# A change to a kernel

A Trainium2 kernel in raw Bass. Each change is traced through the code before it is run; then its result is given, and at the end why.

## The inputs

From the reference program:

~~~python
kernel_name = 'mk_gnn_preln_d2_gnn_r8_5d7da8'
~~~

The reference program's inputs, by name, type and shape:

~~~text
x: float32 [6250, 512]
src: int32 [100000]
dst: int32 [100000]
edge_attr_4: float32 [100000, 4]
edge_attr_8: float32 [100000, 8]
L0_gnn_W0: float32 [512, 512]
L0_gnn_b0: float32 [512]
L0_gnn_lw0: float32 [512, 512]
L0_gnn_lb0: float32 [512]
L0_gnn_g0: float32 [512]
L0_gnn_be0: float32 [512]
L0_gnn_W1: float32 [512, 512]
L0_gnn_b1: float32 [512]
L0_gnn_lw1: float32 [512, 512]
L0_gnn_lb1: float32 [512]
L0_gnn_g1: float32 [512]
L0_gnn_be1: float32 [512]
L0_gnn_pw: float32 [512, 512]
L0_gnn_pb: float32 [512]
L1_gnn_W_up0: float32 [128, 128]
L1_gnn_W_up1: float32 [128, 128]
L1_gnn_W_mlp1: float32 [8, 64]
L1_gnn_W_mlp2: float32 [64, 64]
L1_gnn_W_mlp3: float32 [64, 64]
L1_gnn_W_mlp4: float32 [64, 512]
L1_gnn_W_out0: float32 [256, 128]
L1_gnn_W_out1: float32 [256, 128]
~~~

## The kernel

This version passes the check below. Parts that the changes do not touch are left out, as marked.

~~~python
from contextlib import ExitStack
import concourse.bass as bass
from concourse import mybir
P = 128
N, D, E = 6250, 512, 100000
NW = (N + P - 1) // P
NPAD = NW * P
TAIL = N - (NW - 1) * P
NT = 784
NG = NT // 2
NB = 8
NK = 6
PADW = 8
# ... lines 14 to 20 stand in the diff
RB = 8
EPS = 1e-5
SILU_2MOM = 1.679177
AVG = 10.0
ALU = mybir.AluOpType
ACT = mybir.ActivationFunctionType
F32 = mybir.dt.float32
BF16 = mybir.dt.bfloat16
F16 = mybir.dt.float16
I32 = mybir.dt.int32
X = mybir.AxisListType.X
def build(nc, a, out):
    with ExitStack() as ctx:
        def sb(name, shape, dt=F32):
            return ctx.enter_context(nc.sbuf_tensor(name, shape, dt))
        def sem(name):
            return ctx.enter_context(nc.semaphore(name))
        def dram(name, shape, dt=F32):
            return nc.dram_tensor(name, shape, dt).ap()
        hid_d = dram("hid_d", (NG, P, P))
        tab_d = [dram("tab0_d", (NPAD, 2 * D), F16), dram("tab1_d", (NPAD, 2 * D), F16)]
        r0_d = dram("r0_d", (NPAD, D))
        hl_d = [dram("hl0_d", (NPAD, D)), dram("hl1_d", (NPAD, D))]
        x1_d = dram("x1_d", (NPAD, D))
        up_d = dram("up_d", (NPAD, D))
        ext_d = dram("ext_d", (2, NG))
        rng_d = dram("rng_d", (NW, 2), I32)
        ps = ctx.enter_context(nc.psum_tensor("bank", [P, 8, D], F32))
        bank = [ps[:, i, :] for i in range(8)]
        src_i = sb("src_i", [P, NT + BT], I32)
        dst_f = sb("dst_f", [P, NT])
        y_t = sb("y_t", [P, NT * 4])
        ident = sb("ident", [P, P])
        iota = sb("iota", [P, P])
        iota_w = sb("iota_w", [P, P])
        iota_s = sb("iota_s", [P, P])
        zeros = sb("zeros", [P, D], BF16)
        eps = sb("eps", [P, 1])
        rdeg = sb("rdeg", [P, NW])
        dinv = sb("dinv", [P, NW])
        rng = sb("rng", [P, 2 * NW], I32)
        rngb = sb("rngb", [P, 2, NW + PADW], I32)
        apart = sb("apart", [P, NW])
        dup = sb("dup", [P, 2, NW])
        dse = sb("dse", [P, 2, NW])
        dsq = sb("dsq", [P, NW])
        bound = sb("bound", [P, 2, 8])
        dense_w = sb("dense_w", [P, 5, KC, D])
        W = {k: dense_w[:, i, :, :] for i, k in enumerate(("W0", "lw0", "W1", "lw1", "pw"))}
        wup = sb("wup", [P, 2, P])
        w1 = sb("w1", [2 * RB, P])
        w2 = sb("w2", [P, P])
        w3 = sb("w3", [P, P])
        w4 = sb("w4", [P, D])
        wo = sb("wo", [P, 4, P])
        bia = {k: sb("v_" + k, [P, D]) for k in ("b1", "lb1", "g1", "be1", "pb")}
# ... lines 77 to 86 left out
        dst_g = ring[0:NG // 4, 5 * NT:5 * NT + 1024].bitcast(I32)
# ... lines 88 to 90 left out
        ext = sb("ext", [NG // 4, 2, 4])
# ... lines 92 to 130 left out
        extb = tout[0:NW, :, :].rearrange("p b n -> p (b n)").bitcast(F32)[:, 0:2 * NG].rearrange("p (a g) -> p a g", a=2)
        asc, asc_i, rtmp, rtmp2 = (t[0:NW, 0:NG] for t in (xw, x1, uo, xs))
# ... lines 133 to 169 left out
        first = (0, NG // 8, NG // 4)
        def peeled(eng, stages):
            depth = max(d for d, _ in stages)
            for w in range(depth + 1):
                for d, f in stages:
                    if w - d >= 0:
                        f(w - d)
            with eng.Fori(depth + 1, NW) as w:
                for d, f in stages:
                    f(w - d)
            for w in range(NW, NW + depth):
                for d, f in stages:
                    if w - d < NW:
                        f(w - d)
        def tiles(eng, stages):
            depth = max(d for d, _ in stages)
            first = depth + depth % 2 + 2
# ... lines 187 to 190 left out
            for tile in range(first):
                at(tile)
            with eng.Fori(first // 2, NW // 2) as j:
# ... lines 194 to 198 left out
        def before(eng, sm, tile, back=2):
            if not isinstance(tile, int) or tile >= back:
                eng.wait_ge(sm, tile - (back - 1))
        def after(eng, sm, w, per=1):
            if isinstance(w, int):
# ... lines 204 to 207 left out
        def looped(eng, body, n):
            body(0)
            with eng.Fori(1, n) as i:
                body(i)
        def rows(t, w):
            return t[w * P:(w + 1) * P, :] if isinstance(w, int) else t[bass.ds(w * P, P), :]
        def col(t, w):
            return t[:, w:w + 1] if isinstance(w, int) else t[:, bass.ds(w, 1)]
        def packed(eng, k, w, bits, top, least):
            at = rngb[0:1, k, w:w + 1] if isinstance(w, int) else rngb[0:1, k, bass.ds(w, 1)]
            both = eng.value_load(at, min_val=0, max_val=(top << bits) + top)
            lo = eng.snap(both & ((1 << bits) - 1)).with_bounds(min_val=0, max_val=top - least)
            return lo, eng.snap(both >> bits).with_bounds(min_val=least, max_val=top)
        def window_range(eng, w):
            return packed(eng, 1, w, 9, NG, MINV)
        def block_range(eng, w):
            return packed(eng, 0, w, 8, NT // BT, 1)
        def pick(eng, sel, lo, hi, body):
            if hi - lo == 1:
                body(lo)
                return
            mid = (lo + hi) // 2
            with eng.If(sel < mid):
                pick(eng, sel, lo, mid, body)
            with eng.Else():
                pick(eng, sel, mid, hi, body)
        def over_windows(eng, window):
            window(0)
            with eng.Fori(1, NW - 1) as w:
                window(w)
            window(NW - 1)
        def over_sets(eng, window):
            window(0, 0)
            with eng.Fori(0, NW // 2 - 1) as j:
# ... lines 242 to 260 left out
        def sums(w, h):
            if isinstance(w, int):
# ... lines 263 to 270 left out
        def _(sp):
# ... lines 272 to 292 left out
            sp.dma_start(extb[:, :, :], ext_d.rearrange("(o a) g -> o a g", o=1).broadcast_to([NW, 2, NG])).then_inc(s_extld, 16)
            def load_x(tile, q, b):
                before(sp, n_h, tile)
                if isinstance(tile, int) and tile == NW - 1:
                    sp.dma_start(xin[0:TAIL, b, :], a["x"][N - TAIL:N, :]).then_inc(x_in[b], 16)
                else:
                    sp.dma_start(xin[:, b, :], rows(a["x"], tile)).then_inc(x_in[b], 16)
            def store_table(tile, q, b):
                sp.wait_ge(n_out, tile + 1)
                sp.dma_start(rows(tab_d[0], tile), tout[:, b, :]).then_inc(t_st[b], 16)
                sp.wait_ge(n_hl, tile + 1)
                sp.dma_start(rows(hl_d[0], tile), hl_out[b][:, :]).then_inc(hl_st[b], 16)
            sp.wait_ge(s_rcol, 1)
            sp.dma_start(rng_d, rcol_i[:, :]).then_inc(s_rst, 16)
            sp.wait_ge(s_rst, 16)
            sp.dma_start(rng[:, :], rng_d.rearrange("(o w) k -> o (w k)", o=1).broadcast_to([P, 2 * NW])).then_inc(s_rld, 16)
            tiles(sp, [(0, load_x), (8, store_table)])
            for b in range(2):
                sp.wait_ge(t_st[b], 16 * (NW // 2 + 1 - b))
                sp.wait_ge(hl_st[b], 16 * (NW // 2 + 1 - b))
            for L in range(2):
                S = G[L]
                def load_hl(w, S=S, L=L):
                    after(sp, S["y_read"], w)
                    sp.dma_start(hlw[:, :], rows(hl_d[L], w)).then_inc(S["hl_in"], 16)
                def store_r(w, S=S):
                    sp.wait_ge(S["relu_done"], w + 1)
                    sp.dma_start(rows(r0_d, w), r[:, :]).then_inc(S["r_stored"], 16)
                def store_tab(w, S=S):
                    sp.wait_ge(S["tab_ready"], w + 1)
                    sp.dma_start(rows(tab_d[1], w), tout[:, 0, :]).then_inc(S["tab_stored"], 16)
                def store_hl(w, S=S):
                    sp.wait_ge(S["hl_ready"], w + 1)
                    sp.dma_start(rows(hl_d[1], w), agg[:, :]).then_inc(S["hl_stored"], 16)
                def load_r0(w, S=S):
                    after(sp, S["xs_ready"], w)
                    sp.dma_start(r0w[:, :], rows(r0_d, w)).then_inc(S["r0_in"], 16)
                def load_x(w, S=S):
                    after(sp, S["x1_ready"], w)
                    if isinstance(w, int) and w == NW - 1:
                        sp.dma_start(xw[0:TAIL, :], a["x"][N - TAIL:N, :]).then_inc(S["x_in"], 16)
                    else:
                        sp.dma_start(xw[:, :], rows(a["x"], w)).then_inc(S["x_in"], 16)
                def store_x1(w, S=S):
                    sp.wait_ge(S["x1_ready"], w + 1)
                    sp.dma_start(rows(x1_d, w), x1[:, :]).then_inc(S["x1_stored"], 16)
                def store_up(w, S=S):
                    sp.wait_ge(S["up_ready"], w + 1)
                    sp.dma_start(rows(up_d, w), uo[:, :]).then_inc(S["up_stored"], 16)
                if L == 0:
                    peeled(sp, [(0, load_hl), (1, store_r), (3, store_tab), (3, store_hl)])
                    sp.wait_ge(S["r_stored"], 16 * NW)
                    sp.wait_ge(S["tab_stored"], 16 * NW)
                    sp.wait_ge(S["hl_stored"], 16 * NW)
                else:
                    peeled(sp, [(0, load_hl), (0, load_r0), (2, load_x), (3, store_x1), (4, store_up)])
                    sp.wait_ge(S["x1_stored"], 16 * NW)
                    sp.wait_ge(S["up_stored"], 16 * NW)
            sp.wait_ge(hid_out, 16 * (NG // 4))
            c = sp.alloc_register("sp_tp_count")
# ... lines 353 to 358 stand in the diff
                        sp.wait_ge(M["w_done"], n)
                        sp.reg_add(c, c, 1)
                        sp.dma_start(hid[:, b, :], hid_d[bass.ds(g, 1), :, :].rearrange("g p e -> p (g e)")).then_inc(
                            M["hid_in"][b], 16)
                    pick(sp, sp.snap(n % 2), 0, 2, load)
            def load_x1(w):
                after(sp, M["out_ready"], w)
                sp.dma_start(xw[:, :], rows(x1_d, w)).then_inc(M["x1_in"], 16)
            def store_out(w):
                sp.wait_ge(M["out_ready"], w + 1)
                if isinstance(w, int) and w == NW - 1:
                    sp.dma_start(out[N - TAIL:N, :], x1[0:TAIL, :]).then_inc(M["stored"], 16)
                else:
                    sp.dma_start(rows(out, w), x1[:, :]).then_inc(M["stored"], 16)
            peeled(sp, [(0, hidden), (2, store_out), (1, load_x1)])
            sp.wait_ge(M["stored"], 16 * NW)
        @block.gpsimd
        def _(g_):
            g_.iota(iota_i[:, :], [[1, P]], base=0, channel_multiplier=0).then_inc(s_cst, 1)
            g_.iota(pid_i[:, :], [[1, 1]], base=0, channel_multiplier=1).then_inc(s_cst, 1)
            g_.iota(asc_i[:, :], [[1, NG]], base=1, channel_multiplier=0).then_inc(s_cst, 1)
            g_.iota(wlo_i[:, :], [[1, 1]], base=0, channel_multiplier=P).then_inc(s_cst, 1)
            g_.memset(eps[:, :], EPS).then_inc(s_cst, 1)
            g_.memset(zeros[:, :], 0.0).then_inc(s_cst, 1)
            g_.memset(src_i[:, NT:], 0).then_inc(s_cst, 1)
            g_.memset(ones, 1.0).then_inc(s_cst, 1)
            g_.memset(w1[:, :], 0.0).then_inc(s_wz, 1)
            g_.memset(w2[:, :], 0.0).then_inc(s_wz, 1)
            g_.memset(w3[:, :], 0.0).then_inc(s_wz, 1)
            def affine(tile, q, b):
                g_.wait_ge(n_t, tile + 1)
                g_.tensor_tensor(tn[:, b, :], tn[:, b, :], bia["g0"][:, :], ALU.mult)
                g_.drain()
                before(g_, n_tr, tile)
                g_.tensor_tensor(t32[:, b, :], tn[:, b, :], bia["be0"][:, :], ALU.add).then_inc(n_g, 1)
            tiles(g_, [(0, affine)])
            def gathers(S, table, name, buffers, ring_v, idx_t):
                c = g_.alloc_register(f"pool_{name}_count")
                g_.reg_mov(c, 1)
                def body(w):
                    lo, hi = window_range(g_, w)
                    with g_.Fori(lo, hi) as g:
                        n = g_.snap(c)
                        landed = g_.snap((n + (buffers - 1 - LAG)) // buffers * 32)
                        g_.wait_ge(S["u_used"], n)
                        def gather(b):
                            g_.tensor_copy(idx_t[:, b, :], src_i[:, bass.ds(g * 2, 2)]).then_inc(S["idx_ready"], 1)
                            g_.wait_ge(S["idx_ready"], c)
                            g_.reg_add(c, c, 1)
                            for k in range(2):
                                g_.indirect_dma_start(ring_v[:, b, k, :], None, table,
                                                      bass.IndirectOffsetOnAxis(idx_t[:, b, k:k + 1], 0)).then_inc(S["got"][b], 16)
                            with g_.If(n > LAG):
                                g_.wait_ge(S["got"][(b - LAG) % buffers], landed)
                                g_.nop().then_inc(S["arrived"], 1)
                        pick(g_, g_.snap(n % buffers), 0, buffers, gather)
                peeled(g_, [(0, body)])
                total = g_.snap(c)
                for b in range(buffers):
                    g_.wait_ge(S["got"][b], g_.snap((total - 1 + (buffers - b) % buffers) // buffers * 32))
                g_.nop().then_inc(S["arrived"], LAG)
            def gathers_ahead(S, table, name):
                g, hi, w = (g_.alloc_register(f"pool_{name}_{k}") for k in ("block", "end", "next"))
                c = g_.alloc_register(f"pool_{name}_count")
                g_.reg_mov(c, 1)
                total = g_.value_load(rngb[0:1, 1, NW + PADW - 1:NW + PADW], min_val=NW, max_val=NW * (NT // BT))
                turns = g_.snap((total + (NK - 1)) // NK).with_bounds(min_val=2, max_val=NW * (NT // BT))
                lo_0, hi_0 = block_range(g_, 0)
                g_.reg_mov(g, lo_0)
                g_.reg_mov(hi, hi_0)
                g_.reg_mov(w, 1)
                g_.tensor_copy(idx_b[:, 1, :], src_i[:, bass.ds(g_.snap(lo_0 * BT), BT)]).then_inc(S["idx_ready"], 1)
                def advance():
                    at = g_.snap(w).with_bounds(min_val=1, max_val=NW + PADW - 2)
                    lo, end = packed(g_, 0, at, 8, NT // BT + 1, 1)
                    inside = g_.snap((g_.snap(g) + 1 - g_.snap(hi)) >> 31)
                    g_.reg_mov(g, lo + (g_.snap(g) + 1 - lo) * inside)
                    g_.reg_mov(hi, end + (g_.snap(hi) - end) * inside)
                    g_.reg_mov(w, g_.snap(w) + 1 - inside)
                    return g_.snap(g_.snap(g) * BT).with_bounds(min_val=0, max_val=NT)
                def gather(j, b):
# ... lines 440 to 450 left out
                    if not isinstance(j, int) or b > 0:
# ... lines 452 to 456 left out
                with g_.Fori(1, turns) as j:
# ... lines 458 to 475 left out
        def _(ac):
# ... lines 477 to 520 left out
            for L in range(2):
# ... lines 522 to 562 left out
                def act1(i):
                    ac.wait_ge(m1, i + 1)
                    if not isinstance(i, int) or i > 0:
                        ac.wait_ge(m2, i)
                    ac.activation(hA[:, 0, :], bank[4][:, :], ACT.Silu).then_inc(a1, 1)
                def act2(i):
                    ac.wait_ge(m2, i + 1)
                    if not isinstance(i, int) or i > 0:
                        ac.wait_ge(m3, i)
                    ac.activation(hB[:, 0, :], bank[5][:, :], ACT.Silu).then_inc(a2, 1)
                def act3(i):
                    ac.wait_ge(m3, i + 1)
                    to = hC[:, i % 2, :] if isinstance(i, int) else hC[:, bass.ds(i % 2, 1), :].rearrange("p b n -> p (b n)")
                    ac.activation(to, bank[6][:, :], ACT.Silu).then_inc(a3, 1)
                def load_ef(i):
                    if not isinstance(i, int) or i > 1:
                        ac.wait_ge(ef_in, i * 16)
                        ac.wait_ge(m1, i - 1)
                    to = ef[:, i % 2, :] if isinstance(i, int) else ef[:, bass.ds(i % 2, 1), :].rearrange("p b n -> p (b n)")
                    ac.dma_start(to, a["ef_t"][:, bass.ds(i * D, D)]).then_inc(ef_in, 16)
                def store_hid(i):
                    ac.wait_ge(a3, i + 1)
                    if not isinstance(i, int) or i > 0:
                        ac.wait_ge(hid_out, i * 16)
                    of = hC[:, i % 2, :] if isinstance(i, int) else hC[:, bass.ds(i % 2, 1), :].rearrange("p b n -> p (b n)")
# ... lines 588 to 590 left out
                ac.reg_mov(c, first[L] + 1)
                def radial(w, c=c, L=L):
                    lo, hi = block_range(ac, w)
                    with ac.Fori(lo, hi) as g:
                        n = ac.snap(c)
                        with ac.If(n < first[L + 1] - 3):
# ... lines 597 to 602 left out
                i = first[L]
# ... lines 604 to 614 left out
                if L == 0:
                    peeled(ac, [(1, relu_r), (3, high), (2, copy_at), (0, radial), (1, std), (1, scaled)])
                else:
                    peeled(ac, [(1, relu_r), (2, copy_xT), (4, copy_hT), (0, radial), (3, std), (3, relu_h), (4, up_out)])
                i = first[L + 1] - 1
                act3(i - 2)
                act2(i - 1)
                act1(i)
                store_hid(i - 2)
                act3(i - 1)
                act2(i)
                store_hid(i - 1)
                act3(i)
                store_hid(i)
            c = ac.alloc_register("act_tp_count")
            ac.reg_mov(c, 1)
            ac.wait_ge(hid_out, 16 * (NG // 4))
            ac.nop().then_inc(M["p2"], 1)
            lo_r, hi_r = ac.alloc_register("act_tp_lo"), ac.alloc_register("act_tp_hi")
            def weigh(g):
                n = ac.snap(c)
                u = ring_u[:, bass.ds(ac.snap(n % NU), 1), :, :].rearrange("p b k n -> p (b k) n")
                def pair(b):
                    ac.wait_ge(M["u_used"], n + (NU - 2))
                    ac.copy(yg[:, b, :], y_t[:, bass.ds(g * 8, 8)])
                    ac.drain()
                    ac.wait_ge(M["arrived"], n)
                    for k in range(2):
                        ins = ac.mul(q0[:, b, k, :], u[:, k, P:2 * P], yg[:, b, 4 * k + 1:4 * k + 2])
                    ins.then_inc(M["q0"], 1)
                    ac.wait_ge(M["t2"], n)
                    ac.wait_ge(M["seg_done"], n)
                    for k in range(2):
                        for m in range(3):
                            ac.mul(msg[:, b, k, 1, P + m * P:2 * P + m * P], t2[:, b, k, :],
                                   yg[:, b, 4 * k + 1 + m:4 * k + 2 + m])
                    for k in range(2):
                        ins = ac.mul(oh0[:, b, k, :], oh[:, b, k, :], yg[:, b, 4 * k:4 * k + 1])
                    ins.then_inc(M["p2"], 1)
                    ac.reg_add(c, c, 1)
                pick(ac, ac.snap(n % 2), 0, 2, pair)
            def next_range(w):
                lo, hi = window_range(ac, w)
                ac.reg_mov(lo_r, lo)
                ac.reg_mov(hi_r, hi)
            def keep_a(w, behind=0):
                ac.wait_ge(M["seg_done"], ac.snap(c) + (1 - behind))
                after(ac, M["turned"], w)
                ac.copy(mA[:, :], sums(w, 0)).then_inc(M["mA"], 1)
            def copy_mT(w):
                times = ac.snap(turned_r)
                after(ac, M["o_done"], w)
                ac.wait_ge(M["turned"], times)
                ac.reg_add(turned_r, turned_r, 1)
                ac.copy(mT[:, 0:4, :], sums(w, 0).rearrange("p (c n) -> p c n", c=4)).then_inc(M["mT_a"], 1)
            def window(w):
                lo, hi = ac.snap(lo_r), ac.snap(hi_r)
                if not isinstance(w, int) or w > 0:
# ... lines 673 to 682 stand in the diff
                    weigh(g)
            turned_r = ac.alloc_register("act_tp_turned")
            ac.reg_mov(turned_r, 1)
            next_range(0)
            over_windows(ac, window)
            keep_a(NW - 1)
            copy_mT(NW - 1)
        @block.vector
        def _(ve):
            ve.wait_ge(s_edge, 64)
            ve.tensor_scalar(hi_i[:, :], dst_i[:, :], 7, None, ALU.arith_shift_right)
            ve.tensor_scalar(lo_i[:, :], dst_i[:, :], 127, None, ALU.bitwise_and)
            ve.tensor_copy(dst_f[:, :], dst_i[:, :])
            for h in range(2):
                dg = dst_g[:, :].rearrange("p (q e) -> p q e", q=4)
                ve.tensor_reduce(ext[:, h, :], dg, X, ALU.min if h == 0 else ALU.max)
            ve.drain()
            ve.nop().then_inc(s_gext, 1)
            ve.tensor_copy(hi_f[:, :], hi_i[:, :])
            ve.tensor_copy(lo_f[:, :], lo_i[:, :])
            ve.wait_ge(s_cst, 8)
            ve.tensor_copy(iota[:, :], iota_i[:, :])
            ve.tensor_copy(pid[:, :], pid_i[:, :])
            ve.tensor_copy(asc[:, :], asc_i[:, :])
            ve.tensor_copy(wlo[:, :], wlo_i[:, :])
            ve.drain()
            ve.tensor_scalar(ident[:, :], iota[:, :], pid[:, 0:1], None, ALU.is_equal)
            ve.wait_ge(s_small, 16 * (len(bia) + 4 + 6 + 8))
            ve.tensor_tensor(bia["b0"][:, :], bia["b0"][:, :], bia["lb0"][:, :], ALU.add)
            ve.tensor_tensor(bia["b1"][:, :], bia["b1"][:, :], bia["lb1"][:, :], ALU.add)
            ve.tensor_copy(iota_t[:, :, :], iota[:, :].unsqueeze(2).broadcast_to([P, P, 8]))
            ve.drain()
            def degree_onehots(j):
                for b in range(2):
                    if not isinstance(j, int):
                        ve.wait_ge(oh_used, j * 2 - 1 + b)
                    at = bass.ds((j * 2 + b) * 8, 8)
                    ve.tensor_tensor(ohl[:, b, :, :], iota_t[:, :, :], lo_f[:, at].unsqueeze(1).broadcast_to([P, P, 8]),
                                     ALU.is_equal)
                    ve.tensor_tensor(ohh[:, b, :, :], iota_t[:, 0:NW, :], hi_f[:, at].unsqueeze(1).broadcast_to([P, NW, 8]),
                                     ALU.is_equal).then_inc(oh_rdy, 1)
            looped(ve, degree_onehots, NT // 16)
            ve.wait_ge(s_extld, 16)
            ve.tensor_scalar(rcol[:, 4:5], wlo[:, :], float(P), None, ALU.add)
            ve.tensor_scalar(rtmp[:, :], asc[:, :], -1.0, float(NG + 1), ALU.mult, ALU.add)
            ve.drain()
            ve.scalar_tensor_tensor(out=rtmp2[:, :], in0=extb[:, 1, :], scalar=wlo[:, 0:1], in1=rtmp[:, :],
                                    op0=ALU.is_ge, op1=ALU.mult)
            ve.drain()
            ve.tensor_reduce(rcol[:, 5:6], rtmp2[:, :], X, ALU.max)
            ve.drain()
            ve.tensor_scalar(rcol[:, 6:7], rcol[:, 5:6], -1.0, float(NG), ALU.mult, ALU.add)
            ve.scalar_tensor_tensor(out=rtmp2[:, :], in0=extb[:, 0, :], scalar=rcol[:, 4:5], in1=asc[:, :],
                                    op0=ALU.is_lt, op1=ALU.mult)
            ve.drain()
            ve.tensor_scalar(rcol[:, 0:1], rcol[:, 6:7], float(NG - MINV), None, ALU.min)
            ve.tensor_reduce(rcol[:, 5:6], rtmp2[:, :], X, ALU.max)
            ve.drain()
            ve.scalar_tensor_tensor(out=rcol[:, 1:2], in0=rcol[:, 0:1], scalar=float(MINV), in1=rcol[:, 5:6],
# ... lines 742 to 854 left out
            for L in range(2):
# ... lines 856 to 859 left out
                def onehots(w, S=S, c=c, end=end):
                    lo, hi = block_range(ve, w)
# ... lines 862 to 868 left out
                    if not isinstance(w, int) or w > 0:
# ... lines 870 to 874 left out
                    ve.reg_mov(end, hi - 1)
                    with ve.Fori(lo, hi) as g:
# ... lines 877 to 923 left out
                if L == 0:
                    peeled(ve, [(1, layer_out), (0, onehots), (3, low), (1, second_norm)])
                else:
                    peeled(ve, [(1, layer_out), (0, onehots), (1, project_in), (3, residual)])
# ... lines 928 to 933 left out
            lo_r, hi_r = ve.alloc_register("dve_tp_lo"), ve.alloc_register("dve_tp_hi")
            def messages(g):
                n = ve.snap(c)
                u = ring_u[:, bass.ds(ve.snap(n % NU), 1), :, :].rearrange("p b k n -> p (b k) n")
                def pair(b):
                    w = w_bank[b]
                    ve.wait_ge(M["seg_done"], n)
                    ve.tensor_tensor(oh[:, b, :, :], iota_w[:, :].unsqueeze(1).broadcast_to([P, 2, P]),
                                     dst_f[:, bass.ds(g * 2, 2)].unsqueeze(2).broadcast_to([P, 2, P]), ALU.is_equal)
                    ve.wait_ge(M["arrived"], n)
                    ve.wait_ge(M["w_done"], n + 2)
                    ve.tensor_tensor(t2[:, b, :, :], w[:, :, 2 * P:3 * P], u[:, :, 0:P], ALU.mult).then_inc(M["t2"], 1)
                    ve.tensor_tensor(msg[:, b, :, 0, 0:P], w[:, :, 0:P], u[:, :, 0:P], ALU.mult)
                    ve.wait_ge(M["q0"], n)
                    for k in range(2):
                        ve.scalar_tensor_tensor(out=q1[:, k, :], in0=u[:, k, 2 * P:3 * P],
                                                scalar=yg[:, b, 4 * k + 2:4 * k + 3],
                                                in1=q0[:, b, k, :], op0=ALU.mult, op1=ALU.add)
                    ve.drain()
                    for k in range(2):
                        ve.scalar_tensor_tensor(out=q2[:, k, :], in0=u[:, k, 3 * P:4 * P],
                                                scalar=yg[:, b, 4 * k + 3:4 * k + 4],
                                                in1=q1[:, k, :], op0=ALU.mult, op1=ALU.add)
                    for k in range(2):
                        ve.tensor_tensor(msg[:, b, k, 0, P:].rearrange("p (m u) -> p m u", m=3),
                                         w[:, k, P:2 * P].unsqueeze(1).broadcast_to([P, 3, P]),
                                         u[:, k, P:4 * P].rearrange("p (m u) -> p m u", m=3), ALU.mult)
                    ve.drain()
                    ve.tensor_tensor(msg[:, b, :, 1, 0:P], q2[:, :, :], w[:, :, 3 * P:4 * P], ALU.mult).then_inc(M["u_used"], 1)
                    ve.reg_add(c, c, 1)
                pick(ve, ve.snap(n % 2), 0, 2, pair)
            def next_range(w):
                lo, hi = window_range(ve, w)
                ve.reg_mov(lo_r, lo)
                ve.reg_mov(hi_r, hi)
            def keep_b(w, behind=0):
                ve.wait_ge(M["seg_done"], ve.snap(c) + (1 - behind))
                after(ve, M["turned"], w)
                ve.tensor_copy(mB[:, :], sums(w, 1)).then_inc(M["mB"], 1)
            def copy_mT(w):
                times = ve.snap(turned_r)
                after(ve, M["o_done"], w)
                ve.wait_ge(M["turned"], times)
                ve.reg_add(turned_r, turned_r, 1)
                ve.tensor_copy(mT[:, 4:8, :], sums(w, 1).rearrange("p (c n) -> p c n", c=4)).then_inc(M["mT_b"], 1)
            def finish(w):
                ve.wait_ge(M["x1_in"], (w + 1) * 16)
                ve.wait_ge(M["o_done"], w + 1)
                after(ve, M["stored"], w, 16)
                ve.tensor_tensor(x1[:, 0:P], xw[:, 0:P], sums(w, 0)[:, 0:P], ALU.add)
                ve.tensor_tensor(x1[:, P:].rearrange("p (v m) -> p v m", m=3), xw[:, P:].rearrange("p (v m) -> p v m", m=3),
                                 sums(w, 0)[:, P:].rearrange("p (m v) -> p v m", m=3), ALU.add).then_inc(M["out_ready"], 1)
            def window(w):
                lo, hi = ve.snap(lo_r), ve.snap(hi_r)
                if not isinstance(w, int) or w > 0:
# ... lines 989 to 998 stand in the diff
                    messages(g)
                ve.drain()
                ve.tensor_scalar(iota_w[:, :], iota_w[:, :], float(P), None, ALU.add)
                if not isinstance(w, int) or w > 0:
                    finish(w - 1)
                ve.drain()
            turned_r = ve.alloc_register("dve_tp_turned")
            ve.reg_mov(turned_r, 1)
            next_range(0)
            ve.drain()
            over_windows(ve, window)
            keep_b(NW - 1)
            copy_mT(NW - 1)
            finish(NW - 1)
        @block.tensor
        def _(pe):
            pe.wait_ge(s_wsc, 1)
            def touch(t, n, start):
                return pe.matmul(t, zeros[:, 0:P], zeros[:, 0:n], start=start, stop=not start, skip_group_check=True)
            def degrees(j, b):
                pe.wait_ge(oh_rdy, j * 2 + 1 + b)
                for t in range(8):
                    ins = pe.matmul(bank[6][:, 0:NW], ohl[:, b, :, t], ohh[:, b, :, t], start=False, stop=False,
                                    skip_group_check=True)
                ins.then_inc(oh_used, 1)
            def histogram(j):
                degrees(j, 0)
                degrees(j, 1)
            touch(bank[6][:, 0:NW], NW, True)
            looped(pe, histogram, NT // 16)
            touch(bank[6][:, 0:NW], NW, False).then_inc(deg_sum, 1)
            for L in range(2):
                pe.wait_ge(sq_ready, L + 1)
                for i in range(KC):
                    ins = pe.matmul(bank[7 - 2 * L][:, :], ones, wsq[:, i, :], start=(i == 0), stop=(i == KC - 1))
                ins.then_inc(sq_sum, 1)
            pe.wait_ge(deg_ready, 1)
            def turn_tile(tile, q, b):
                pe.wait_ge(n_g, tile + 1)
                before(pe, n_ht, tile)
                for i in range(4):
                    ins = pe.transpose(bank[b][:, i * P:(i + 1) * P], t32[:, b, i * P:(i + 1) * P], ident[:, :])
                ins.then_inc(n_tr, 1)
            def project_tile(tile, q, b):
                pe.wait_ge(n_ht, tile + 1)
                before(pe, n_out, tile)
                before(pe, n_hl, tile)
                for i in range(4):
                    pe.matmul(bank[2 + b][:, :], AT[:, b * 4 + i, :], W["W0"][:, i, :], start=(i == 0), stop=(i == 3))
                for i in range(4):
                    ins = pe.matmul(bank[4 + b][:, :], AT[:, b * 4 + i, :], W["lw0"][:, i, :], start=(i == 0),
                                    stop=(i == 3))
                ins.then_inc(n_mm, 1)
            tiles(pe, [(0, turn_tile), (1, project_tile)])
            pe.wait_ge(n_hl, NW)
            pe.wait_ge(s_blocks, 1)
            for L in range(2):
# ... lines 1056 to 1062 left out
                def layer1(i):
                    pe.wait_ge(ef_in, (max(i, 1) + 1) * 16 if isinstance(i, int) else i * 16 + 16)
                    if not isinstance(i, int) or i > 0:
                        pe.wait_ge(a1, i)
                    at = ef[:, i % 2, :] if isinstance(i, int) else ef[:, bass.ds(i % 2, 1), :].rearrange("p b n -> p (b n)")
                    pe.matmul(bank[4][:, :], w1[:, :], at, start=True, stop=True).then_inc(m1, 1)
                def layer2(i):
                    pe.wait_ge(a1, i + 1)
                    if not isinstance(i, int) or i > 0:
                        pe.wait_ge(a2, i)
                    pe.matmul(bank[5][:, :], w2[:, :], hA[:, 0, :], start=True, stop=True).then_inc(m2, 1)
                def layer3(i):
                    pe.wait_ge(a2, i + 1)
                    if not isinstance(i, int) or i > 0:
                        pe.wait_ge(a3, i)
                    pe.matmul(bank[6][:, :], w3[:, :], hB[:, 0, :], start=True, stop=True).then_inc(m3, 1)
                def edge_sum(w, S=S, L=L, c=c, v_r=v_r):
                    lo, hi = block_range(pe, w)
                    after(pe, S["y_read"], w)
                    def visit(slot, at, first):
                        for k in range(BT):
                            for h in range(2):
                                ins = pe.matmul(bank[0][:, :],
                                                ohp_b[:, bass.ds(at, 1), k, :].rearrange("p b n -> p (b n)"),
                                                ring_b[:, bass.ds(slot, 1), k, h, :].rearrange("p b n -> p (b n)"),
                                                start=(first and k == 0 and h == 0), stop=False, skip_group_check=True)
                                if k == 0 and h == 0 and not first:
# ... lines 1090 to 1092 left out
                    if not isinstance(w, int) or w > 0:
# ... lines 1094 to 1099 left out
                    with pe.Fori(lo, hi) as g:
# ... lines 1101 to 1105 left out
                        with pe.If(n < first[L + 1] - first[L] - 3):
                            i = pe.snap(n + first[L])
# ... lines 1108 to 1150 left out
                    ins.then_inc(S["up_done"], 1)
                i = first[L]
                layer1(i)
                layer2(i)
                layer1(i + 1)
                layer3(i)
                layer2(i + 1)
                layer1(i + 2)
                if L == 0:
                    peeled(pe, [(2, turn), (0, edge_sum), (2, dense), (3, lambda w: None)])
                else:
                    peeled(pe, [(2, turn_xs), (4, turn_h), (0, edge_sum), (2, project), (4, up)])
                i = first[L + 1] - 1
                layer3(i - 2)
                layer2(i - 1)
                layer1(i)
                layer3(i - 1)
                layer2(i)
                layer3(i)
                pe.wait_ge(a3, first[L + 1])
            c = pe.alloc_register("pe_tp_count")
            pe.reg_mov(c, 1)
            pe.wait_ge(G[1]["up_ready"], NW)
            pe.wait_ge(G[1]["y_read"], NW)
            pe.wait_ge(G[1]["x1_ready"], NW)
            pe.nop().then_inc(M["w_done"], 2)
            pe.nop().then_inc(M["seg_done"], 2)
            def edge_weights(n, b):
                pe.wait_ge(M["hid_in"][b], 16 if isinstance(n, int) else pe.snap((n + 1) // 2 * 16))
                if not isinstance(n, int):
                    pe.wait_ge(M["u_used"], n + (NU - 2))
                for k in range(2):
                    ins = pe.matmul(w_bank[b][:, k, :], hid[k * HID:(k + 1) * HID, b, :],
                                    w4[k * HID:(k + 1) * HID, :], start=True, stop=True)
                ins.then_inc(M["w_done"], 1)
            def sum_pair(n, b, p, first):
                pe.wait_ge(M["u_used"], n + NU)
                pe.wait_ge(M["p2"], n + 1)
                for k in range(2):
                    for h in range(2):
                        ins = pe.matmul(sums(p, h), (oh0, oh)[h][:, b, k, :], msg[:, b, k, h, :], start=(first and k == 0),
                                        stop=False, skip_group_check=True)
                ins.then_inc(M["seg_done"], 1)
            def turn_m(w, p):
                pe.wait_ge(M["mA"], w + 1)
                pe.wait_ge(M["mB"], w + 1)
                for i in range(8):
                    sr = (mA if i < 4 else mB)[:, (i % 4) * P:(i % 4 + 1) * P]
                    ins = pe.transpose(sums(p, i // 4)[:, (i % 4) * P:(i % 4 + 1) * P], sr, ident[:, :])
                ins.then_inc(M["turned"], 1)
            def out_product(w, p):
                pe.wait_ge(M["mT_a"], w + 1)
                pe.wait_ge(M["mT_b"], w + 1)
                for i in range(4):
                    first, second = (0, 4) if i == 0 else (4 + i, i)
                    o = sums(p, 0)[:, i * P:(i + 1) * P]
# ... lines 1207 to 1218 stand in the diff
                lo, hi = window_range(pe, w)
                if not isinstance(w, int) or w > 1:
                    pe.wait_ge(M["out_ready"], w - 1)
                step(p, first=True)
# ... lines 1223 to 1240 stand in the diff
            turn_m(NW - 1, 0)
            out_product(NW - 1, 0)
_SHORT = {"W0": "L0_gnn_W0", "b0": "L0_gnn_b0", "lb0": "L0_gnn_lb0", "g0": "L0_gnn_g0", "be0": "L0_gnn_be0",
          "W1": "L0_gnn_W1", "b1": "L0_gnn_b1", "lb1": "L0_gnn_lb1", "g1": "L0_gnn_g1", "be1": "L0_gnn_be1",
          "pb": "L0_gnn_pb", "W_up0": "L1_gnn_W_up0", "W_up1": "L1_gnn_W_up1", "W_mlp1": "L1_gnn_W_mlp1",
          "W_mlp2": "L1_gnn_W_mlp2", "W_mlp3": "L1_gnn_W_mlp3", "W_mlp4": "L1_gnn_W_mlp4",
          "W_out0": "L1_gnn_W_out0", "W_out1": "L1_gnn_W_out1", "x": "x"}
def kernel(**inputs):
    import numpy as _np
    import concourse.bacc as _bacc
    from concourse import mybir as _mybir
    from concourse.bass_utils import run_bass_kernel_spmd as _run
    nc = _bacc.Bacc("TRN2", target_bir_lowering=False, num_devices=1)
    laid = {k: _np.asarray(inputs[v]) for k, v in _SHORT.items()}
    for k, v in (("lw0", "L0_gnn_lw0"), ("lw1", "L0_gnn_lw1"), ("pw", "L0_gnn_pw")):
        laid[k] = _np.asarray(inputs[v]).T
    pad = NT * P - E
    src, dst = _np.asarray(inputs["src"]), _np.asarray(inputs["dst"])
    ea, ef = _np.asarray(inputs["edge_attr_4"]), _np.asarray(inputs["edge_attr_8"])
    laid["src_t"] = _np.pad(src, (0, pad)).reshape(NT, P).T
    laid["dst_t"] = _np.pad(dst, (0, pad), constant_values=-1).reshape(NT, P).T
    laid["dst_g"] = _np.pad(dst, (0, pad), mode="edge").reshape(NG // 4, 4 * 256)
    laid["ea_t"] = _np.pad(ea, ((0, pad), (0, 0))).reshape(NT, P, 4).transpose(1, 0, 2).reshape(P, NT * 4)
    laid["ef_t"] = (_np.pad(ef, ((0, pad), (0, 0))).reshape(NG, 2, P, RB).transpose(1, 3, 0, 2)
                    .reshape(2 * RB, NG * P))
    arrays, args = {}, {}
    for name, v in laid.items():
        v = _np.ascontiguousarray(v)
        arrays[f"in_{name}_dram"] = v
        args[name] = nc.dram_tensor(f"in_{name}_dram", v.shape, _mybir.dt.from_np(v.dtype), kind="ExternalInput").ap()
    out = nc.dram_tensor("out_0_dram", (N, D), _mybir.dt.float32, kind="ExternalOutput").ap()
    build(nc, args, out)
    r = _run(nc, [arrays], core_ids=[0])
    return r.results[0]["out_0_dram"]
~~~

## The check

Each version is built for the chip and then run in the instruction-level simulator with its race detector on. The run must end, and the outputs must be finite and agree with the reference within bounds. A version can fail by a data race, a semaphore race, a deadlock, NaN or inf, wrong values, a read of memory that it has not written, or a refusal by the build. The simulator fills memory that was never written with NaN and refuses most reads of bytes that still belong to an earlier tile.

## Change 1, to the kernel above

~~~diff
--- before.py
+++ after.py
@@ -14,7 +14,7 @@
 NV = 4
 BT = 4
 LAG = 1
-MINV = 7
+MINV = 4
 NU = 4
 KC = D // P
 HID = 64
@@ -353,6 +353,10 @@
             sp.reg_mov(c, 1)
             def hidden(w):
                 lo, hi = window_range(sp, w)
+                some(lo, hi)
+                if isinstance(w, int) and w == NW - 1:
+                    some(hi - 2, hi)
+            def some(lo, hi):
                 with sp.Fori(lo, hi) as g:
                     n = sp.snap(c)
                     def load(b):
@@ -673,10 +677,9 @@
                     with ac.Fori(lo, lo + 2) as g:
                         weigh(g)
                     keep_a(w - 1, 2)
-                    with ac.Fori(lo + 2, lo + 4) as g:
-                        weigh(g)
+                    weigh(ac.snap(lo + 2))
                     copy_mT(w - 1)
-                    lo = ac.snap(lo + 4)
+                    lo = ac.snap(lo + 3)
                 if not isinstance(w, int) or w < NW - 1:
                     next_range(w + 1)
                 with ac.Fori(lo, hi) as g:
@@ -989,10 +992,9 @@
                     with ve.Fori(lo, lo + 2) as g:
                         messages(g)
                     keep_b(w - 1, 2)
-                    with ve.Fori(lo + 2, lo + 4) as g:
-                        messages(g)
+                    messages(ve.snap(lo + 2))
                     copy_mT(w - 1)
-                    lo = ve.snap(lo + 4)
+                    lo = ve.snap(lo + 3)
                 if not isinstance(w, int) or w < NW - 1:
                     next_range(w + 1)
                 with ve.Fori(lo, hi) as g:
@@ -1207,12 +1209,11 @@
                     pe.matmul(o, mT[:, first, :], wo[:, 0 if i == 0 else 2, :], start=True, stop=False)
                     ins = pe.matmul(o, mT[:, second, :], wo[:, 1 if i == 0 else 3, :], start=False, stop=True)
                 ins.then_inc(M["o_done"], 1)
-            def step(p, ahead=True, first=False):
+            def step(p, first=False):
                 n = pe.snap(c)
                 def one(b):
                     sum_pair(n, b, p, first)
-                    if ahead:
-                        edge_weights(n + 2, b)
+                    edge_weights(n + 2, b)
                 pick(pe, pe.snap(n % 2), 0, 2, one)
                 pe.reg_add(c, c, 1)
             def window(w, p):
@@ -1223,18 +1224,11 @@
                 step(p)
                 if not isinstance(w, int) or w > 0:
                     turn_m(w - 1, 1 - p)
-                with pe.Fori(lo + 2, lo + 4) as g:
-                    step(p)
+                step(p)
                 if not isinstance(w, int) or w > 0:
                     out_product(w - 1, 1 - p)
-                if not isinstance(w, int) or w < NW - 1:
-                    with pe.Fori(lo + 4, hi) as g:
-                        step(p)
-                else:
-                    with pe.Fori(lo + 4, hi - 2) as g:
-                        step(p)
-                    step(p, ahead=False)
-                    step(p, ahead=False)
+                with pe.Fori(lo + 3, hi) as g:
+                    step(p)
             edge_weights(1, 1)
             edge_weights(2, 0)
             over_sets(pe, window)
~~~

### Trace

1. The diff, hunk by hunk.
 - `MINV` goes from 7 to 4. It reaches `window_range`, `rcol[:, 0:1]` and `rcol[:, 1:2]`.
 - SP: the body of `hidden` moves into `some(lo, hi)`. A second call `some(hi - 2, hi)` stands under `isinstance(w, int) and w == NW - 1`. It touches `hid`, `M["hid_in"][b]` and `sp_tp_count`.
 - ACT: after `keep_a`, one `weigh(lo + 2)` replaces two trips, and the rest starts at lo + 3.
 - DVE: the same for `messages`, `keep_b` and `copy_mT`.
 - PE `step`: the `ahead` flag goes, so `edge_weights(n + 2, b)` always runs. It touches `w_bank`, `w_done` and `hid_in`.
 - PE `window`: one step between `turn_m` and `out_product`, then `Fori(lo + 3, hi)` in every window, the last one included.

2. Range arithmetic. NW = 49, NG = 392. The field lo is bounded by top - least = 388, and lo + 2 is at most 390. `y_t` at g*8 = 3120 with 8 columns ends at 3128 of 3136. `dst_f` at 780 with 2 columns ends at 782 of 784. Both fit. A window of 4 pairs gives PE 1 + 1 + 1 steps plus one loop trip; ACT and DVE do 2 + 1 + 1 in windows after the first. The counts agree on the three engines.

3. Can the shorter lead before `copy_mT` lock the engines? Let s be the first pair of window w. PE primes `seg_done` with 2, so after `sum_pair(n)` it is n + 2. After two pairs ACT has c = s + 2, and `keep_a(w - 1, 2)` waits for s + 2 - 1 = s + 1, which is pair s - 1, the last of the previous window. PE sums s and s + 1, then `turn_m` waits for mA and mB, both available. ACT and DVE work on s + 2, which waits `seg_done` of s + 2, met by pair s. Then `copy_mT` waits `turned`, which PE raises before its step s + 2. Of ACT and DVE, PE step s + 2 needs only work that they issued before `copy_mT`. `out_product` then waits mT_a and mT_b. No cycle is formed by the move.

4. Is the old sum half safe? PE window w uses p and turns 1 - p. `out_product(w - 1, 1 - p)` still follows mT_a and mT_b, each raised after the read of the sums. Before window w reuses its half, `pe.wait_ge(M["out_ready"], w - 1)` orders `finish(w - 2)` first. Moving `out_product` one step earlier keeps that chain.

5. Now the end of the stream. Let T be the number of pairs over all windows. `edge_weights(1, 1)` and `edge_weights(2, 0)` open it, and each step n issues `edge_weights(n + 2, b)`. Formerly the last two steps had `ahead=False`, so the highest index was T, matching T loads by SP. Now step T - 1 issues index T + 1 and step T issues T + 2. These need two more loads of `hid`.

6. What does index T + 1 wait for? `pe.wait_ge(M["hid_in"][b], ... (n + 1) // 2 * 16)`. Take T = 400: index 401 has b = 1 and needs 402 // 2 = 201 loads, or 3216. Loads 1..400 give 200 odd ones, or 3200. Take T = 401: index 402 has b = 0 and needs 403 // 2 = 201 loads; loads 1..401 give 200 even ones. Either parity is 16 short unless an extra load comes.

7. Does SP issue the extra loads? They would be correct if issued: load T + 1 waits `w_done` of T + 1, which `edge_weights(T - 1)` supplies, since index m raises it to m + 2. The question is whether the guard ever holds. SP runs `peeled(sp, [(0, hidden), (2, store_out), (1, load_x1)])`.
 - depth = 2. The first Python loop runs w = 0, 1, 2 and calls `hidden(0)`, `hidden(1)`, `hidden(2)` with ints.
 - `eng.Fori(depth + 1, NW)` is Fori(3, 49). Its w is the loop's runtime value, and the body is traced once with it. Windows 3 to 48 of `hidden` come from here.
 - The last Python loop runs w = 49 and 50. For d = 0, `w - d < NW` is 49 < 49, false, then 50 < 49, false. `hidden` is not called.
 So `hidden` never gets the int 48. `store_out`, with d = 2, gets 47 and 48 as ints at w = 49 and 50, which is why the same guard works there.

8. Could Fori hand out a Python int? `rows` chooses `bass.ds(w * P, P)` when w is not an int, and a body traced once for 46 trips cannot see w as the int 48. In the traced call `isinstance(w, int)` is False, and the `and` stops before the comparison. The extra `some(hi - 2, hi)` is therefore emitted nowhere.

9. Is any other increment of `hid_in` available? In the printed lines only `load` raises `M["hid_in"][b]`. Lines 263 to 270, where M is made, are left out, but the passing form reads count (n + 1) // 2 * 16 from the first pair. A surplus there would let that wait pass before its load in every pair, so one cannot be assumed.

10. Follow the stall. At step T - 1 PE does `sum_pair(T - 1)`, then stops in `edge_weights(T + 1)` on `hid_in`. PE is one in-order instruction stream, so `sum_pair(T)` never runs and `seg_done` stays at T + 1. ACT and DVE can finish pair T (it waits `seg_done` of T). Then `keep_a(NW - 1)` waits `seg_done` of c + 1 = T + 2, never reached, and `keep_b` likewise. `finish(NW - 1)` waits `o_done` of 49, which never comes. SP stops at `store_out(48)` waiting `out_ready` of 49. All four wait for ever.

11. Anything met earlier? The `w_bank` reuse still waits `u_used` of n + NU - 2, which is message n - 2. SP's ordinary loads wait `w_done` of n, which frees the buffer. In `hidden`, `some` is a later local definition, bound before `peeled` runs, and c is the same register. `weigh` and `messages` outside a Fori use snapped values within bounds; PE already takes steps that way. Left-out lines 742 onwards may use MINV, and nothing printed there shows a fault.

12. Weighing: the missing two hidden loads are certain on every schedule and every T, and the stall comes before the last window finishes. No race or wrong value is found ahead of it. The forecast is a hang, with PE waiting on `hid_in` at the next-to-last pair.

Verdict before the run: it deadlocks (chance of passing: 3 in 100).

### Result

The version deadlocked.

~~~text
DeadlockException: Deadlock detected!
simulate(): machine quiescent with 5 timeline(s) still parked — deadlock:
  The program has branches, so an instruction said to be still to come may never run.
  Core 0: PE is stuck at I-12506 (EventSemaphore, just before kernel.py:1185): tp_hidden_in1 (Sem232) is 3520 and must be >= 3536. Everything found on this core that adds to it has run; SP I-581 (DMACopy, kernel.py:365) is the last in program order.
  Core 0: PL is stuck at I-12549 (EventSemaphore): barrier_Pool_Activation_PE_DVE_SP_gather (Sem96) is 0 and must be >= 4. ACT I-12540 (Drain, just after kernel.py:673) would add 1, but comes 6 instructions after I-5479, where ACT is stuck; 3 more instructions would add to it.
  Core 0: ACT is stuck at I-5479 (EventSemaphore, just before kernel.py:667): tp_seg_done (Sem217) is 441 and must be >= 442. PE I-12477 (Matmult, kernel.py:1193) adds 1 on each pass of its loop, and PE is stuck in that loop at I-12506; 1 more instruction would add to it.
  Core 0: DVE is stuck at I-8357 (EventSemaphore, just before kernel.py:975): tp_seg_done (Sem217) is 441 and must be >= 442. PE I-12477 (Matmult, kernel.py:1193) adds 1 on each pass of its loop, and PE is stuck in that loop at I-12506; 1 more instruction would add to it.
  Core 0: SP is stuck at I-614 (DMACopy, kernel.py:374): tp_out_ready (Sem225) is 48 and must be >= 49. DVE I-8369 (TensorTensor, kernel.py:987) would add 1, but comes 7 instructions after I-8357, where DVE is stuck.
~~~

## Trying a fix

Steps 6 and 7 found it. With T = 440, PE waits at `tp_hidden_in1` for 3536, that is 221 loads, and has 3520, since `some(hi - 2, hi)` was never emitted. A repair must issue both loads before `store_out(47)`, which may need them when the last window is short.

~~~diff
--- before.py
+++ after.py
@@ -355,5 +355,7 @@
                 lo, hi = window_range(sp, w)
                 some(lo, hi)
+            def spare(w):
                 if isinstance(w, int) and w == NW - 1:
+                    lo, hi = window_range(sp, w)
                     some(hi - 2, hi)
             def some(lo, hi):
@@ -375,5 +377,5 @@
                 else:
                     sp.dma_start(rows(out, w), x1[:, :]).then_inc(M["stored"], 16)
-            peeled(sp, [(0, hidden), (2, store_out), (1, load_x1)])
+            peeled(sp, [(0, hidden), (1, spare), (2, store_out), (1, load_x1)])
             sp.wait_ge(M["stored"], 16 * NW)
         @block.gpsimd
~~~

At w = 49 the stage at distance 1 receives the int 48, so two loads follow `hidden(48)` and precede `store_out(47)`. Their `w_done` counts come from steps T - 3 and T - 2, which need no later SP work. PE waits for both loads, and no message reads their products. The remaining risk is a fault near the end that the stall hid, or one in left-out lines that use `MINV`; it looks small. Chance of passing: 88 in 100.

The patched version passed the check.

The pass confirms that both loads are now issued and that the stream ends with `MINV` at 4; the patched version was not run on a chip. It cures the fault and gives up no part of the change. The try says that a repair "must issue both loads before `store_out(47)`". That is stricter than the code asks. In a last window of four pairs `store_out(47)` needs only load T + 1, through step T - 1, which stands before `out_product(47)`; in a longer one it needs neither. Load T + 2 is needed only by step T, and so by `store_out(48)`. No printed line shows another place to mend.

## Why change 1 failed

The rule is that a stage passed to `peeled` at distance 0 never receives the int `NW - 1`: its last windows come from the traced loop, and only stages at distance 1 or more are called with 48. The rule comes from the code of `peeled`. Before the change `ahead=False` in the last two steps kept PE from asking for loads beyond the last pair, so SP needed no tail.

A chip would hang too (not run). The wait cannot be met, and the Trainium skill's page "Debugging Trainium Hangs" lists unsatisfiable semaphore waits as a cause of hangs.

The trace in hindsight. The forecast before the first run was right, and step 7 decided it by running `peeled` by hand. Step 6 had chosen 400 and 401 as trial totals, and its formula holds for the real 440.

Step 9 rested on left-out lines for other increments of `hid_in`. The message settles that doubt, since everything found that adds to that semaphore had run. Step 11 left unseen uses of `MINV` open; the patched version passed with the same `MINV = 4`, which settles that for this check.

To carry over. When a prefetch loses its end-of-stream exception, count the consumer's last waits against the producer's loads. Then run the pipelining helper by hand, to see whether a stage guarded by `isinstance(w, int) and w == NW - 1` is ever called with that int at its distance.
